# A change to a kernel

A Trainium2 kernel in raw Bass. Each change is traced through the code before it is run; then its result is given, and at the end why.

## The inputs

The reference program's inputs, by name, type and shape:

~~~text
x: float32 [4, 512, 128]
ctx_1024: float32 [4, 32, 128]
L0_xattn_Wq: float32 [128, 128]
L0_xattn_Wk: float32 [128, 128]
L0_xattn_Wv: float32 [128, 128]
L0_xattn_gru_wih: float32 [384, 128]
L0_xattn_gru_whh: float32 [384, 128]
L0_xattn_gru_bih: float32 [384]
L0_xattn_gru_bhh: float32 [384]
L0_xattn_slot_norm_w: float32 [128]
L0_xattn_input_norm_w: float32 [128]
L0_ffn_Wg: float32 [128, 8]
L0_ffn_W1: float32 [8, 128, 512]
L0_ffn_W2: float32 [8, 512, 128]
~~~

## The kernel

This version passes the check below. Parts that the changes do not touch are left out, as marked.

~~~python
import concourse.bass as bass
from concourse import mybir
from contextlib import ExitStack
def slot_attention_and_switch_ffn(
    nc: bass.Bass,
    x: bass.AP,
    ctx_in: bass.AP,
    Wq: bass.AP,
    Wk: bass.AP,
    Wv: bass.AP,
    wih: bass.AP,
    whh: bass.AP,
# ... lines 13 to 20 left out
):
# ... lines 22 to 26 left out
    AX = mybir.AxisListType.X
    P = 128
    B, N, D = x.shape
    M = ctx_in.shape[1]
    G3 = wih.shape[0]
    E = Wg.shape[1]
    H = W1.shape[2]
    CAP = N // E
    NG = 2
    BG = B // NG
    C = N // P
    CG = BG * C
    J = H // P
    NP = E // 2
    KG = BG * M
    NH = N // 2
    HS = [(hf, i) for hf in range(2) for i in range(BG)]
    SQ = 32
    NB = NH // SQ
    ITERS = 3
    HALVES = ITERS * NG
    EPS_RMS = 1e-6
# ... lines 49 to 55 stand in the diff
        def sb(name, shape, dt=f32):
            return ctx.enter_context(nc.sbuf_tensor(name, shape, dt))
        def sem(name):
            return ctx.enter_context(nc.semaphore(name))
        def sems(name, n):
            return [sem(f"{name}{i}") for i in range(n)]
        x_tok = sb("x_tok", [P, B * C, D])
        xn_tok = sb("xn_tok", [P, B * C, D])
        xT = sb("xT", [P, B, N])
        h = sb("h", [P, B, N])
        h2 = sb("h2", [P, B, N])
        Wq_t = sb("Wq_t", [P, D])
# ... lines 68 to 75 left out
        Wg_c = sb("Wg_c", [P, E])
# ... lines 77 to 82 left out
        VW = [sb(f"VW{b}", [P, G3]) for b in range(B)]
        W1_t = sb("W1_t", [P, E, H])
        W2_t = sb("W2_t", [P, E, J, D])
# ... lines 86 to 88 left out
        mean_w = sb("mean_w", [P, M])
        fold = sb("fold", [P, P])
        tri = sb("tri", [P, P], bf16)
# ... lines 92 to 98 stand in the diff
        rstd = sb("rstd", [P, B * C])
        gelu_one = sb("gelu_one", [P, 1])
        nmr = sb("nmr", [P, B * C])
        ssq = sb("ssq", [P, 1])
        rho_c = sb("rho_c", [P, 1])
        mse = [sb(f"mse{g}", [P, NB]) for g in range(NG)]
        rho = [sb(f"rho{g}", [P, NB]) for g in range(NG)]
        rhoT = [sb(f"rhoT{g}", [P, NH]) for g in range(NG)]
        sc = [sb(f"sc{g}", [P, NH]) for g in range(NG)]
        smax = [sb(f"smax{g}", [P, 1]) for g in range(NG)]
        nmax = [sb(f"nmax{g}", [P, 1]) for g in range(NG)]
# ... lines 110 to 127 left out
        lg = sb("lg", [P, B * C, E])
        lmax = sb("lmax", [P, B * C])
        lex = sb("lex", [P, B * C, E])
        lsum = sb("lsum", [P, B * C])
        gate = sb("gate", [P, B * C])
        first = sb("first", [P, B * C, E])
        fmax = sb("fmax", [P, B * C])
        mask = sb("mask", [P, B * C, E], bf16)
        mpos = sb("mpos", [P, B * C, E])
# ... lines 137 to 139 left out
        slot = sb("slot", [P, B * C])
        slot_r = sb("slot_r", [P, B * C], f32r)
        x_hi = sb("x_hi", [P, B * C, D], f32r)
        x_lo = sb("x_lo", [P, B * C, D], f32r)
        disp = sb("disp", [P, 2, C, N], f32r)
        comb = [sb(f"comb{k}", [P, B, N], f32r) for k in range(2)]
        y_hi = sb("y_hi", [P, 2, B, D], f32r)
        y_lo = sb("y_lo", [P, 2, B, D], f32r)
# ... lines 148 to 154 stand in the diff
        res = h
        ps = ctx.enter_context(nc.psum_tensor("ps", [P, 8, N], f32))
        bank = [ps[:, i, :] for i in range(8)]
        gate_bank = [ps[:, 2 * i:2 * i + 2, :] for i in range(BG)]
        RV = [a[:, :, 0:NH] for a in gate_bank]
        HV = [a[:, :, NH:N] for a in gate_bank]
# ... lines 161 to 169 stand in the diff
        vw_bank = [bank[1], bank[6], bank[5], bank[0]]
# ... lines 171 to 177 stand in the diff
        bn_set = sem("bn_set")
        w1_in, w2_in = sem("w1_ld"), sem("w2_ld")
        out_done = sem("out_done")
        pool_set, dve_set, fold_set = (sem(n) for n in ("pool_set", "dve_set", "fold_set"))
        xstat, xmv, xrstd, xnorm, xnT, hinit, xTp, xTc = (
            sem(n) for n in ("xstat", "xmv", "xrstd", "xnorm", "xnT", "hinit", "xTp", "xTc"))
        cssq, crho, cnorm, wtr, wtr_c, kv_p, kv_c, m_p, m_c, vw_p, vw_c, hb_set = (
            sem(n) for n in ("cssq", "crho", "cnorm", "wtr", "wtr_c", "kv_p", "kv_c", "m_p", "m_c", "vw_p", "vw_c", "hb_set"))
        names = ["h_ready", "sq", "ms", "msT", "mse", "rho", "rhoT", "smax", "nmax", "exp", "einv",
# ... lines 187 to 199 stand in the diff
        def halves(a):
            return a.rearrange("p (f n) -> p f n", f=2)
        @block.sync
        def _(sp):
            def load_x(b):
                sp.dma_start(x_tok[:, b * C:(b + 1) * C, :],
# ... lines 206 to 208 left out
            sp.dma_start(Wq_t[:, :], Wq).then_inc(wq_in, 16)
            sp.dma_start(whh_t[:, :, :], whh.rearrange("(a p) d -> p a d", p=P)).then_inc(whh_in, 16)
            sp.dma_start(bias_rows[0:3, :], bih.rearrange("(a d) -> a d", d=D)).then_inc(bias_in, 16)
            sp.dma_start(bias_rows[3:6, :], bhh.rearrange("(a d) -> a d", d=D)).then_inc(bias_in, 16)
            sp.dma_start(Wg_t[:, :], Wg).then_inc(wg_in, 16)
            sp.dma_start(wih_t[:, :, :], wih.rearrange("(a p) d -> p a d", p=P)).then_inc(wih_in, 16)
            load_x(2)
            load_x(3)
            sp.wait_ge(bn_set, 1)
            for k in range(2):
                sp.dma_start(bn_rows[k * M:k * M + 1, :],
                             bhh[2 * D:G3].rearrange("(a d) -> a d", d=D)).then_inc(bn_in, 16)
            sp.wait_ge(wih_in, 16)
# ... lines 222 to 228 stand in the diff
        @block.gpsimd
        def _(pool):
            nc.gpsimd.memset(ident[:, :], 0.0).then_inc(pool_set, 1)
            nc.gpsimd.memset(tri[:, :], 1.0).then_inc(pool_set, 1)
            pool.wait_ge(pool_set, 2)
            nc.gpsimd.affine_select(out=ident[:, :], in_=ident[:, :], compare_op=ALU.not_equal, fill=1.0,
                                    base=0, pattern=[[-1, P]], channel_multiplier=1).then_inc(pool_set, 1)
            nc.gpsimd.affine_select(out=tri[:, :], in_=tri[:, :], compare_op=ALU.is_gt, fill=0.0,
                                    base=0, pattern=[[1, P]], channel_multiplier=-1).then_inc(pool_set, 1)
            nc.gpsimd.iota(slot_iota[:, :], [[1, N]], base=0, channel_multiplier=0,
# ... lines 239 to 245 stand in the diff
            nc.gpsimd.tensor_scalar(rho_c[:, :], ssq[:, :], 1.0 / D, EPS_RMS, ALU.mult, ALU.add).then_inc(crho, 1)
            pool.wait_ge(crho, 1)
            nc.gpsimd.tensor_tensor(rho_c[:, :], rho_c[:, :], mhalf[:, 0:1], ALU.pow).then_inc(crho, 1)
            def x_rstd(b):
                cs = slice(b * C, (b + 1) * C)
                pool.wait_ge(xmv, (b + 1) * C)
                nc.gpsimd.tensor_scalar(rstd[:, cs], mv[:, cs, 1], 1.0, EPS_LN, ALU.mult, ALU.add).then_inc(xrstd, 1)
                pool.wait_ge(xrstd, 2 * b + 1)
                nc.gpsimd.tensor_tensor(rstd[:, cs], rstd[:, cs], mhalf[:, 0:C], ALU.pow).then_inc(xrstd, 1)
# ... lines 255 to 270 left out
            def z_scale(g, i, t):
                s, b, k = S[g], batch(g, i), BG * t + i + 1
                pool.wait_ge(s["tz"], k)
                nc.gpsimd.tensor_scalar(d_b[:, b, :], z_b[:, b, :], 0.5, 0.5, ALU.mult, ALU.add).then_inc(s["z"], 1)
            def z_times(g, i, t):
                s, b, k = S[g], batch(g, i), BG * t + i + 1
                pool.wait_ge(s["z"], k)
                nc.gpsimd.tensor_tensor(d_b[:, b, :], d_b[:, b, :], h[:, b, :], ALU.mult).then_inc(s["zh"], 1)
            def x2_rstd(b):
                cs = slice(b * C, (b + 1) * C)
                pool.wait_ge(x2mv, (b + 1) * C)
# ... lines 282 to 299 stand in the diff
            for half in range(HALVES - 1):
                t, g = divmod(half, NG)
                ot, og = divmod(half + 1, NG)
# ... lines 303 to 306 left out
                z_times(g, 1, t)
            t, g = ITERS - 1, NG - 1
            z_scale(g, 0, t)
# ... lines 310 to 323 stand in the diff
            act.dma_start(norm_rows[0:1, :], slot_w.rearrange("(a d) -> a d", d=D)).then_inc(norms_in, 16)
            act.dma_start(norm_rows[1:2, :], input_w.rearrange("(a d) -> a d", d=D)).then_inc(norms_in, 16)
            act.dma_start(Wk_t[:, :], Wk).then_inc(wkv_in, 16)
            act.dma_start(Wv_t[:, :], Wv).then_inc(wkv_in, 16)
            act.wait_ge(pool_set, 4)
            nc.scalar.activation(ident_r[:, :], ident[:, :], ACT.Copy)
            def x_out(b):
                act.wait_ge(xTp, b + 1)
                nc.scalar.activation(xT[:, b, :], (x_bank[b] if b < 2 else late_x_bank[b - 2])[:, :],
                                     ACT.Copy).then_inc(xTc, 1)
# ... lines 334 to 367 left out
            def reset(g, i, t):
                s, b, k = S[g], batch(g, i), BG * t + i + 1
                act.wait_ge(s["rh"], k)
                nc.scalar.activation(halves(r_b[:, b, :]), RV[i], ACT.Tanh, bias=half_b[:, 0:1],
                                     scale=0.5).then_inc(s["tr"], 1)
            def update(g, i, t):
                s, b, k = S[g], batch(g, i), BG * t + i + 1
                act.wait_ge(s["zp"], k)
                nc.scalar.activation(halves(z_b[:, b, :]), ZV[i], ACT.Tanh, bias=half_b[:, 1:2],
                                     scale=0.5).then_inc(s["tz"], 1)
            def candidate(g, i, t):
                s, b, k = S[g], batch(g, i), BG * t + i + 1
                act.wait_ge(s["xn"], k)
                nc.scalar.activation(halves(n_b[:, b, :]), HV[i], ACT.Tanh, bias=cols[:, 2:3]).then_inc(s["n"], 1)
            def x2_out(b):
                cs = slice(b * C, (b + 1) * C)
                act.wait_ge(x2P, b + 1)
                nc.scalar.activation(x2_tok[:, cs, :], back2_bank[b][:, :].rearrange("p (c d) -> p c d", d=D),
                                     ACT.Copy).then_inc(x2c, 1)
            def x2_norm(b):
                act.wait_ge(x2nm, b + 1)
                for c in range(b * C, (b + 1) * C):
                    nc.scalar.activation(xln[:, c, :], x2_tok[:, c, :], ACT.Identity, bias=nmr[:, c:c + 1],
# ... lines 391 to 404 stand in the diff
                                     ACT.Copy).then_inc(xeC, 1)
            def rows_out(b):
                act.wait_ge(srP, b + 1)
                nc.scalar.activation(srow[:, b, :], row_bank[b][:, :], ACT.Copy).then_inc(srC, 1)
            def gelu_table():
                act.wait_ge(dve_set, 3)
                nc.scalar.activation(gelu_one[:, :], mhalf[:, 0:1], ACT.Gelu_apprx_tanh)
# ... lines 412 to 424 left out
            for half in range(HALVES - 1):
# ... lines 426 to 431 left out
                candidate(g, 0, t)
                candidate(g, 1, t)
                exps(og, ot)
                if t + 1 < ITERS:
                    square(g, 0, t + 1)
                    square(g, 1, t + 1)
            t, g = ITERS - 1, NG - 1
            reset(g, 0, t)
            reset(g, 1, t)
# ... lines 441 to 498 stand in the diff
            v.memset(mean_w[:, :], 1.0 / D).then_inc(dve_set, 1)
            v.memset(ones_b[:, :], 1.0).then_inc(dve_set, 1)
            v.memset(mhalf[:, :], -0.5).then_inc(dve_set, 1)
# ... lines 502 to 504 left out
            v.tensor_scalar(center[:, :], ident[:, :], -1.0 / D, None, ALU.add).then_inc(dve_set, 1)
            dve.wait_ge(ctx_in_s, 16)
            v.tensor_tensor_reduce(out=ctx_sq[:, :], in0=ctx_t[:, :], in1=ctx_t[:, :], scale=1.0, scalar=0.0,
                                   op0=ALU.mult, op1=ALU.add, accum_out=ssq[:, 0:1]).then_inc(cssq, 1)
# ... lines 509 to 594 left out
            def weigh_n(g, i, t):
                s, b, k = S[g], batch(g, i), BG * t + i + 1
                dve.wait_ge(s["tz"], k)
                dve.wait_ge(s["n"], k)
                v.scalar_tensor_tensor(out=n_b[:, b, :], in0=z_b[:, b, :], scalar=-1.0, in1=n_b[:, b, :],
                                       op0=ALU.add, op1=ALU.mult).then_inc(s["c"], 1)
# ... lines 601 to 606 left out
            def final_x(b):
                g, i = b // BG, b % BG
                dve.wait_ge(xTc, b + 1)
                dve.wait_ge(S[g]["h_ready"], BG * ITERS + i + 1)
                v.tensor_tensor(xT[:, b, :], xT[:, b, :], h[:, b, :], ALU.add).then_inc(x2T, 1)
# ... lines 612 to 616 left out
            def half_bn():
# ... lines 618 to 620 left out
                v.scalar_tensor_tensor(out=bn_half[M:2 * M, :], in0=bn_rows[M:2 * M, :], scalar=0.5,
                                       in1=bn_half[M:2 * M, :].bitcast(f32), op0=ALU.mult,
                                       op1=ALU.subtract).then_inc(bn_set, 1)
            def x2_stats(b):
                dve.wait_ge(x2c, b + 1)
                for c in range(b * C, (b + 1) * C):
                    v.bn_stats(stats[:, c, :], x2_tok[:, c, :]).then_inc(x2st, 1)
                for c in range(b * C, (b + 1) * C):
                    dve.wait_ge(x2st, c + 1)
                    v.bn_aggr(mv[:, c, :], stats[:, c, :]).then_inc(x2mv, 1)
            def x2_shift(b):
                cs = slice(b * C, (b + 1) * C)
# ... lines 633 to 643 stand in the diff
                v.tensor_tensor(x_lo[:, cs, :], xln[:, cs, :], x_hi[:, cs, :].bitcast(f32),
# ... lines 645 to 694 stand in the diff
            x_stats(2)
            x_stats(3)
            spread_rho(0, 0)
# ... lines 698 to 706 left out
            for half in range(HALVES - 1):
# ... lines 708 to 714 left out
                weigh_n(g, 0, t)
                weigh_n(g, 1, t)
# ... lines 717 to 720 left out
                spread_inv(og, ot)
                attention(og, ot)
                if t + 1 < ITERS:
# ... lines 724 to 790 stand in the diff
            tr = nc.tensor.transpose
            pe.wait_ge(pool_set, 4)
            def x_T(b):
# ... lines 794 to 796 left out
                to = x_bank[b] if b < 2 else late_x_bank[b - 2]
                for c in range(C):
                    last = tr(to[:, c * P:(c + 1) * P], x_tok[:, b * C + c, :], ident[:, :])
                last.then_inc(xTp, 1)
            def norm_T(b):
# ... lines 802 to 808 left out
                for c in range(C):
                    last = tr(x_bank[b][:, c * P:(c + 1) * P], xn_tok[:, b * C + c, :], ident[:, :])
# ... lines 811 to 891 left out
            def slots_n(g, i, t):
                s, b = S[g], batch(g, i)
                for hf in range(2):
                    mm(HV[i][:, hf, :], bn_half[:, :], one_r[:, :].broadcast_to([P, NH]), start=False, stop=False,
                       skip_group_check=True)
                for hf in range(2):
                    last = mm(HV[i][:, hf, :], whhT[:, 2 * P:3 * P], h[:, b, hf * NH:(hf + 1) * NH], start=False,
                              stop=False, skip_group_check=True)
                last.then_inc(s["hn"], 1)
            def slots_z(g, i, t):
# ... lines 902 to 913 left out
                for hf in range(2):
                    mm(ZV[i][:, hf, :], whhT[:, P:2 * P], h[:, b, hf * NH:(hf + 1) * NH], start=True, stop=False,
                       skip_group_check=True)
            def attn_gate(g, i, gate, to):
                b = batch(g, i)
                for hf in range(2):
                    p = hf * KG + i * M
                    last = mm(to[:, hf, :], VW[b][p:p + M, gate * P:(gate + 1) * P], attn[g][p:p + M, :],
                              start=False, stop=True, skip_group_check=True)
                return last
            def attn_r(g, t):
                pe.wait_ge(S[g]["attn"], t + 1)
                for i in range(BG):
                    attn_gate(g, i, 0, RV[i]).then_inc(S[g]["rh"], 1)
            def attn_z(g, t):
                for i in range(BG):
                    attn_gate(g, i, 1, ZV[i]).then_inc(S[g]["zp"], 1)
            def attn_n(g, t):
                pe.wait_ge(S[g]["q"], BG * (t + 1))
# ... lines 933 to 985 stand in the diff
            pe.wait_ge(m_c, 3)
            pe.wait_ge(kv_c, 2)
            def wih_T():
                pe.wait_ge(wih_in, 16)
                for a in range(3):
                    last = tr(bank[2][:, a * P:(a + 1) * P], wih_t[:, a, :], ident[:, :])
                last.then_inc(wtr, 1)
# ... lines 993 to 1017 left out
            for half in range(HALVES - 1):
# ... lines 1019 to 1031 left out
                if t + 1 < ITERS:
                    scores(g, t + 1)
                    mean_squares(g, t + 1)
            t, g = ITERS - 1, NG - 1
            attn_r(g, t)
            slots_z(g, 0, t)
            attn_z(g, t)
            attn_n(g, t)
            x2_back(0)
# ... lines 1041 to 1119 stand in the diff
def kernel(**inputs):
    import numpy as _np
    import concourse.bacc as _bacc
# ... lines 1123 to 1135 left out
~~~

## The check

Each version is built for the chip and then run in the instruction-level simulator with its race detector on. The run must end, and the outputs must be finite and agree with the reference within bounds. A version can fail by a data race, a semaphore race, a deadlock, NaN or inf, wrong values, a read of memory that it has not written, or a refusal by the build. The simulator fills memory that was never written with NaN and refuses most reads of bytes that still belong to an earlier tile.

## Change 1, to the kernel above

~~~diff
--- before.py
+++ after.py
@@ -49,7 +49,7 @@
     EPS_ATT = 1e-6
     EPS_LN = 1e-5
     SCALE = float(D) ** -0.5
-    DVE_HOT = [4, 4, 3, 3]
+    STEPS = NG * NP
     DROPPED = 1024.0
     ctx = ExitStack()
     with ctx:
@@ -92,7 +92,7 @@
         ones_b = sb("ones_b", [P, P], bf16)
         slot_iota = sb("slot_iota", [P, N])
         pair_iota = sb("pair_iota", [P, NP])
-        rev = sb("rev", [P, C, E])
+        rev = sb("rev", [P, CG, E])
         mhalf = sb("mhalf", [P, B * C])
         stats = sb("stats", [P, B * C, 6])
         mv = sb("mv", [P, B * C, 2])
@@ -148,7 +148,7 @@
         x2_tok = xn_tok
         xln = x_tok
         srow = q_b
-        hid = [a[:, :, :].rearrange("p b n -> p (b n)").rearrange("p (e j s) -> p e j s", e=2, j=J)
+        hid = [a[:, 0:BG, :].rearrange("p b n -> p (b n)").rearrange("p (e j s) -> p e j s", e=2, j=J)
                for a in (r_b, z_b)]
         xe = h2[:, :, :].rearrange("p b n -> p (b n)").rearrange("p (e b c) -> p e b c", e=E, b=B)
         oT = d_b
@@ -161,9 +161,10 @@
         ZV = [ps[:, 2 * (BG + i):2 * (BG + i) + 2, 0:NH] for i in range(BG)]
         sc_ps, ms_ps = bank[4][:, NH:N], bank[5][:, NH:N]
         sum_ps, den_ps = bank[6][:, NH:NH + 1], bank[7][:, NH:N]
-        tok_bank = [bank[0], bank[1], bank[4], bank[5]]
-        back2_bank = [bank[4], bank[5], bank[6], bank[7]]
-        row_bank = [bank[0], bank[1], bank[4], bank[5]]
+        acc_bank = [bank[4], bank[5]]
+        back2_bank = [bank[4], bank[5], bank[0], bank[1]]
+        choice_bank = [bank[6], bank[0]]
+        row_bank = [bank[4], bank[5], bank[0], bank[1]]
         disp_bank = [bank[2], bank[3], bank[0], bank[1]]
         x_bank = [bank[6], bank[7], bank[2], bank[3]]
         late_x_bank = [bank[1], bank[0]]
@@ -171,7 +172,7 @@
         VW_ORDER = [0, 3, 1, 2]
         hid_bank = [bank[2], bank[3]]
         y_bank = [bank[6], bank[7]]
-        back_bank = [bank[2], bank[3], bank[6], bank[7]]
+        back_bank = [bank[0], bank[1], bank[2], bank[3]]
         x_in = sems("x_in", B)
         ctx_in_s, wkv_in, wq_in, wih_in, whh_in = (sem(n) for n in ("ctx_ld", "wkv_ld", "wq_ld", "wih_ld", "whh_ld"))
         norms_in, bias_in, bn_in, wg_in = sem("norms_ld"), sem("bias_ld"), sem("bn_ld"), sem("wg_ld")
@@ -187,13 +188,13 @@
                  "den", "denT", "denc", "deni", "rdT", "attn", "omax", "fmx", "fold",
                  "rh", "xn", "zp", "tr", "hn", "q", "tz", "z", "zh", "n", "c"]
         S = [{k: sem(f"{k}_{'AB'[g]}") for k in names} for g in range(NG)]
-        x2T, x2P, x2st, x2mv, x2rs, x2nm, x2ln, x2lv, x2c, xhi, xlo, xlv = (
-            sem(n) for n in ("x2T", "x2P", "x2st", "x2mv", "x2rs", "x2nm", "x2ln", "x2lv", "x2c", "xhi", "xlo", "xlv"))
-        lgP, lmx, dl, gl, lx, ls, gt, fi, fm, mk, posP, pl, dspP = (
-            sem(n) for n in ("lgP", "lmx", "dl", "gl", "lx", "ls", "gt", "fi", "fm", "mk", "posP", "pl", "dspP"))
-        dsp, xeP, xeC, srP, srC, cmb, hidP, hidC, yP, yh, yl, accP, oTs, backP, go, fin = (
+        x2T, x2P, x2st, x2mv, x2rs, x2nm, x2ln, x2c, xhi, xlv = (
+            sem(n) for n in ("x2T", "x2P", "x2st", "x2mv", "x2rs", "x2nm", "x2ln", "x2c", "xhi", "xlv"))
+        lgP, lmx, dl, gl, lx, ls, gt, fi, fm, mk, posP, pl = (
+            sem(n) for n in ("lgP", "lmx", "dl", "gl", "lx", "ls", "gt", "fi", "fm", "mk", "posP", "pl"))
+        dsp, xeP, xeC, srP, srC, cmb, hidP, hidC, yP, yh, yl, accP, accD, oTs, oTv, backP, go, fin = (
             sem(n) for n in ("dsp", "xeP", "xeC", "srP", "srC", "cmb", "hidP", "hidC", "yP", "yh", "yl",
-                             "accP", "oTs", "backP", "go", "fin"))
+                             "accP", "accD", "oTs", "oTv", "backP", "go", "fin"))
         block = ctx.enter_context(nc.Block())
         def batch(g, i):
             return BG * g + i
@@ -222,7 +223,7 @@
             sp.dma_start(W1_t[:, :, :], W1.rearrange("e d h -> d e h")).then_inc(w1_in, 16)
             sp.dma_start(W2_t[:, :, :, :], W2.rearrange("e (j p) d -> p e j d", p=P)).then_inc(w2_in, 16)
             for b in range(B):
-                sp.wait_ge(fin, (C, 2 * C, 2 * C + 1, 2 * C + 2)[b])
+                sp.wait_ge(fin, (C, 2 * C, 3 * C, 3 * C + 1)[b])
                 sp.dma_start(out[b].rearrange("(c p) d -> p c d", p=P),
                              res[:, b, :].rearrange("p (c d) -> p c d", d=D)).then_inc(out_done, 16)
             sp.wait_ge(out_done, 16 * B)
@@ -239,7 +240,7 @@
                            allow_small_or_imprecise_dtypes=True).then_inc(pool_set, 1)
             nc.gpsimd.iota(pair_iota[:, :], [[P, NP]], base=0, channel_multiplier=1,
                            allow_small_or_imprecise_dtypes=True).then_inc(pool_set, 1)
-            nc.gpsimd.iota(rev[:, :, :], [[0, C], [-1, E]], base=E, channel_multiplier=0,
+            nc.gpsimd.iota(rev[:, :, :], [[0, CG], [-1, E]], base=E, channel_multiplier=0,
                            allow_small_or_imprecise_dtypes=True).then_inc(pool_set, 1)
             pool.wait_ge(dve_set, 3)
             pool.wait_ge(cssq, 1)
@@ -282,18 +283,6 @@
                 nc.gpsimd.tensor_scalar(rstd[:, cs], mv[:, cs, 1], 1.0, EPS_LN, ALU.mult, ALU.add).then_inc(x2rs, 1)
                 pool.wait_ge(x2rs, 2 * b + 1)
                 nc.gpsimd.tensor_tensor(rstd[:, cs], rstd[:, cs], mhalf[:, 0:C], ALU.pow).then_inc(x2rs, 1)
-            def dispatch_hot(b):
-                pool.wait_ge(pl, 6 * b + 5)
-                if b >= 2:
-                    pool.wait_ge(xeP, b - 1)
-                for c in range(DVE_HOT[b], C):
-                    nc.gpsimd.tensor_scalar(disp[:, b % 2, c, :], slot_iota[:, :], slot[:, b * C + c:b * C + c + 1],
-                                            None, ALU.is_equal).then_inc(dspP, 1)
-            def x_low(b):
-                cs = slice(b * C, (b + 1) * C)
-                pool.wait_ge(xhi, b + 1)
-                nc.gpsimd.tensor_tensor(x_lo[:, cs, :], xln[:, cs, :], x_hi[:, cs, :].bitcast(f32),
-                                        ALU.subtract).then_inc(xlo, 1)
             rho_step(0, 0)
             x_rstd(2)
             x_rstd(3)
@@ -310,14 +299,8 @@
             z_times(g, 0, t)
             z_scale(g, 1, t)
             z_times(g, 1, t)
-            x2_rstd(0)
-            x2_rstd(1)
-            x_low(0)
-            x_low(1)
-            x2_rstd(2)
-            x2_rstd(3)
-            dispatch_hot(2)
-            dispatch_hot(3)
+            for b in range(B):
+                x2_rstd(b)
         @block.scalar
         def _(act):
             act.dma_start(ctx_t[:, :], ctx_in.rearrange("b m d -> (b m) d")).then_inc(ctx_in_s, 16)
@@ -391,14 +374,12 @@
                                          scale=rstd[:, c:c + 1]).then_inc(x2ln, 1)
             def x_high(b):
                 cs = slice(b * C, (b + 1) * C)
-                if b < 2:
-                    act.wait_ge(x2ln, (b + 1) * C)
-                else:
-                    act.wait_ge(x2lv, (b - 1) * C)
+                act.wait_ge(x2ln, (b + 1) * C)
                 nc.scalar.activation(x_hi[:, cs, :], xln[:, cs, :], ACT.Copy).then_inc(xhi, 1)
-            def gate_exp():
-                act.wait_ge(gl, 1)
-                nc.scalar.activation(lex[:, :, :], lg[:, :, :], ACT.Exp).then_inc(lx, 1)
+            def gate_exp(g):
+                cs = slice(g * CG, (g + 1) * CG)
+                act.wait_ge(gl, g + 1)
+                nc.scalar.activation(lex[:, cs, :], lg[:, cs, :], ACT.Exp).then_inc(lx, 1)
             def dispatched_out(b):
                 act.wait_ge(xeP, b + 1)
                 nc.scalar.activation(xe[:, :, b, :], disp_bank[b][:, :].rearrange("p (e c) -> p e c", c=CAP),
@@ -441,58 +422,73 @@
             update(g, 0, t)
             update(g, 1, t)
             candidate(g, 0, t)
+            candidate(g, 1, t)
             x2_out(0)
-            candidate(g, 1, t)
             x2_out(1)
             x2_norm(0)
             x_high(0)
             x2_norm(1)
             x_high(1)
-            x2_out(2)
+            gate_exp(0)
+            gelu_table()
+            dispatched_out(0)
+            dispatched_out(1)
+            def gelu(s):
+                if s == 1:
+                    act.wait_ge(S[1]["zh"], BG * ITERS)
+                if s >= 2:
+                    act.wait_ge(yP, s - 1)
+                for e in range(2):
+                    act.wait_ge(hidP, 2 * s + e + 1)
+                    nc.scalar.activation(hid[s % 2][:, e, :, :],
+                                         hid_bank[e][:, :].rearrange("p (j s) -> p j s", j=J),
+                                         ACT.Gelu_apprx_tanh).then_inc(hidC, 1)
+            def y_high(s):
+                act.wait_ge(yP, s + 1)
+                if s >= 2:
+                    act.wait_ge(accP, s - 1)
+                nc.scalar.activation(y_hi[:, s % 2, 0:BG, :],
+                                     y_bank[s % 2][:, 0:BG * D].rearrange("p (b d) -> p b d", d=D),
+                                     ACT.Copy).then_inc(yh, 1)
+            def summed_out(b):
+                act.wait_ge(accD, b + 1)
+                nc.scalar.activation(oT[:, b, :], acc_bank[b % BG][:, :], ACT.Copy).then_inc(oTs, 1)
+            gelu(0)
             rows_out(0)
             rows_out(1)
+            x2_out(2)
             x2_out(3)
+            gelu(1)
+            y_high(0)
+            x2_norm(2)
+            gelu(2)
             x_high(2)
+            x2_norm(3)
             x_high(3)
-            dispatched_out(0)
-            dispatched_out(1)
+            y_high(1)
+            gelu(3)
+            dispatched_out(2)
+            y_high(2)
+            dispatched_out(3)
+            y_high(3)
             rows_out(2)
-            gate_exp()
-            dispatched_out(2)
-            gelu_table()
-            dispatched_out(3)
             rows_out(3)
-            def gelu(k):
-                for e in range(2):
-                    for half in range(2):
-                        n = (2 * k + e) * 2 + half
-                        act.wait_ge(hidP, n + 1)
-                        dst = hid[k % 2][:, e, 2 * half:2 * half + 2, :]
-                        if k >= 2:
-                            act.wait_ge(yP, k - 1)
-                        nc.scalar.activation(dst, hid_bank[half][:, :].rearrange("p (a s) -> p a s", s=B * CAP),
-                                             ACT.Gelu_apprx_tanh).then_inc(hidC, 1)
-            def y_high(k):
-                act.wait_ge(yP, k + 1)
-                if k >= 2:
-                    act.wait_ge(accP, k - 1)
-                nc.scalar.activation(y_hi[:, k % 2, :, :], y_bank[k % 2][:, :].rearrange("p (b d) -> p b d", d=D),
-                                     ACT.Copy).then_inc(yh, 1)
-            gelu(0)
-            for k in range(NP):
-                if k + 1 < NP:
-                    gelu(k + 1)
-                y_high(k)
-            for b in range(B):
-                act.wait_ge(accP, NP - 1 + b + 1)
-                nc.scalar.activation(oT[:, b, :], tok_bank[b][:, :], ACT.Copy).then_inc(oTs, 1)
-            act.wait_ge(gt, 1)
-            for b in range(2, B):
-                act.wait_ge(backP, b + 1)
-                for c in range(C):
-                    n = b * C + c
-                    nc.scalar.activation(oT[:, b, c * P:(c + 1) * P], back_bank[b][:, c * P:(c + 1) * P], ACT.Copy,
-                                         scale=gate[:, n:n + 1]).then_inc(go, 1)
+            gelu(4)
+            summed_out(0)
+            summed_out(1)
+            for s in range(NP, STEPS):
+                if s + 1 < STEPS:
+                    gelu(s + 1)
+                else:
+                    gate_exp(1)
+                y_high(s)
+            summed_out(2)
+            act.wait_ge(gt, 2)
+            act.wait_ge(backP, B)
+            for c in range(C):
+                n = (B - 1) * C + c
+                nc.scalar.activation(oT[:, B - 1, c * P:(c + 1) * P], back_bank[B - 1][:, c * P:(c + 1) * P],
+                                     ACT.Copy, scale=gate[:, n:n + 1]).then_inc(go, 1)
         @block.vector
         def _(dve):
             v = nc.vector
@@ -633,11 +629,6 @@
                 dve.wait_ge(x2rs, 2 * b + 2)
                 v.scalar_tensor_tensor(out=nmr[:, cs], in0=mv[:, cs, 0], scalar=-1.0, in1=rstd[:, cs],
                                        op0=ALU.mult, op1=ALU.mult).then_inc(x2nm, 1)
-            def x2_norm(b):
-                dve.wait_ge(x2rs, 2 * b + 2)
-                for c in range(b * C, (b + 1) * C):
-                    v.tensor_scalar(xln[:, c, :], x2_tok[:, c, :], mv[:, c, 0:1], rstd[:, c:c + 1],
-                                    ALU.subtract, ALU.mult).then_inc(x2lv, 1)
             def x_low(b):
                 cs = slice(b * C, (b + 1) * C)
                 dve.wait_ge(xhi, b + 1)
@@ -645,50 +636,52 @@
                                 ALU.subtract).then_inc(xlv, 1)
             def wide(a, cs):
                 return a[:, cs].unsqueeze(2).broadcast_to([P, cs.stop - cs.start, E])
-            def choose(b):
-                cs = slice(b * C, (b + 1) * C)
-                logits = back2_bank[b][:, 0:C * E].rearrange("p (c e) -> p c e", e=E)
-                dve.wait_ge(lgP, b + 1)
-                v.reduce_max(lmax[:, cs], logits, AX).then_inc(lmx, 1)
-                dve.wait_ge(lmx, b + 1)
-                v.tensor_tensor(lg[:, cs, :], logits, wide(lmax, cs), ALU.subtract).then_inc(dl, 1)
-                dve.wait_ge(dl, b + 1)
+            def choices(g):
+                return choice_bank[g][:, 0:CG * E].rearrange("p (c e) -> p c e", e=E)
+            def choose(g):
+                cs = slice(g * CG, (g + 1) * CG)
+                dve.wait_ge(lgP, BG * (g + 1))
+                v.reduce_max(lmax[:, cs], choices(g), AX).then_inc(lmx, 1)
+                dve.wait_ge(lmx, g + 1)
+                v.tensor_tensor(lg[:, cs, :], choices(g), wide(lmax, cs), ALU.subtract).then_inc(dl, 1)
+                dve.wait_ge(dl, g + 1)
                 v.scalar_tensor_tensor(out=first[:, cs, :], in0=lg[:, cs, :], scalar=0.0, in1=rev[:, :, :],
                                        op0=ALU.is_ge, op1=ALU.mult).then_inc(fi, 1)
-                dve.wait_ge(fi, b + 1)
+                dve.wait_ge(fi, g + 1)
                 v.reduce_max(fmax[:, cs], first[:, cs, :], AX).then_inc(fm, 1)
-                dve.wait_ge(fm, b + 1)
+                dve.wait_ge(fm, g + 1)
                 v.tensor_tensor(mask[:, cs, :], first[:, cs, :], wide(fmax, cs), ALU.is_equal).then_inc(mk, 1)
-            def place(b):
-                cs = slice(b * C, (b + 1) * C)
-                dve.wait_ge(posP, b + 1)
-                v.tensor_tensor(mpos[:, cs, :], back2_bank[b][:, 0:C * E].rearrange("p (c e) -> p c e", e=E),
-                                mask[:, cs, :], ALU.mult).then_inc(pl, 1)
-                dve.wait_ge(pl, 6 * b + 1)
+            def place(g):
+                cs = slice(g * CG, (g + 1) * CG)
+                dve.wait_ge(posP, g + 1)
+                v.tensor_tensor(mpos[:, cs, :], choices(g), mask[:, cs, :], ALU.mult).then_inc(pl, 1)
+                dve.wait_ge(pl, 6 * g + 1)
                 v.reduce_sum(posr[:, cs], mpos[:, cs, :], AX).then_inc(pl, 1)
-                dve.wait_ge(pl, 6 * b + 2)
+                dve.wait_ge(pl, 6 * g + 2)
                 v.tensor_scalar(over[:, cs], posr[:, cs], float(CAP), DROPPED, ALU.is_ge, ALU.mult).then_inc(pl, 1)
                 v.scalar_tensor_tensor(out=slot0[:, cs], in0=fmax[:, cs], scalar=-float(CAP), in1=posr[:, cs],
                                        op0=ALU.mult, op1=ALU.add).then_inc(pl, 1)
-                dve.wait_ge(pl, 6 * b + 4)
+                dve.wait_ge(pl, 6 * g + 4)
                 v.scalar_tensor_tensor(out=slot[:, cs], in0=slot0[:, cs], scalar=float(CAP * E), in1=over[:, cs],
                                        op0=ALU.add, op1=ALU.add).then_inc(pl, 1)
-                dve.wait_ge(pl, 6 * b + 5)
+                dve.wait_ge(pl, 6 * g + 5)
                 v.tensor_copy(slot_r[:, cs], slot[:, cs]).then_inc(pl, 1)
             def dispatch_hot(b):
                 if b >= 2:
                     dve.wait_ge(xeP, b - 1)
-                for c in range(DVE_HOT[b]):
+                for c in range(C):
                     v.tensor_scalar(disp[:, b % 2, c, :], slot_iota[:, :], slot[:, b * C + c:b * C + c + 1], None,
                                     ALU.is_equal).then_inc(dsp, 1)
-            def scale_logits():
-                dve.wait_ge(x2rs, 2 * B)
-                v.tensor_tensor(lg[:, :, :], lg[:, :, :], wide(rstd, slice(0, B * C)), ALU.mult).then_inc(gl, 1)
-            def gates():
-                dve.wait_ge(lx, 1)
-                v.reduce_sum(lsum[:, :], lex[:, :, :], AX).then_inc(ls, 1)
-                dve.wait_ge(ls, 1)
-                v.reciprocal(gate[:, :], lsum[:, :]).then_inc(gt, 1)
+            def scale_logits(g):
+                cs = slice(g * CG, (g + 1) * CG)
+                dve.wait_ge(x2rs, 2 * BG * (g + 1))
+                v.tensor_tensor(lg[:, cs, :], lg[:, cs, :], wide(rstd, cs), ALU.mult).then_inc(gl, 1)
+            def gates(g):
+                cs = slice(g * CG, (g + 1) * CG)
+                dve.wait_ge(lx, g + 1)
+                v.reduce_sum(lsum[:, cs], lex[:, cs, :], AX).then_inc(ls, 1)
+                dve.wait_ge(ls, g + 1)
+                v.reciprocal(gate[:, cs], lsum[:, cs]).then_inc(gt, 1)
             half_biases()
             half_bn()
             squares(0, 0)
@@ -724,67 +717,87 @@
                     squares(g, t + 1)
             t, g = ITERS - 1, NG - 1
             final_x(0)
+            final_x(1)
             reset_hn(g, 0, t)
             reset_hn(g, 1, t)
-            final_x(1)
+            weigh_n(g, 0, t)
             x2_stats(0)
-            weigh_n(g, 0, t)
+            x2_stats(1)
             choose(0)
+            x2_shift(0)
+            x2_shift(1)
+            weigh_n(g, 1, t)
+            place(0)
+            dispatch_hot(0)
+            x_low(0)
+            dispatch_hot(1)
+            scale_logits(0)
+            x_low(1)
             new_slots(g, 0, t)
             final_x(2)
-            weigh_n(g, 1, t)
-            x2_shift(0)
-            x2_stats(1)
             new_slots(g, 1, t)
-            choose(1)
             final_x(3)
-            place(0)
-            x2_shift(1)
-            place(1)
-            dispatch_hot(0)
-            x2_stats(2)
-            choose(2)
-            dispatch_hot(1)
-            x2_stats(3)
-            x2_norm(2)
-            place(2)
-            choose(3)
-            dispatch_hot(2)
-            x_low(2)
-            x2_norm(3)
-            scale_logits()
-            place(3)
-            dispatch_hot(3)
-            x_low(3)
-            gates()
-            def combine_hot(k):
-                if k >= 2:
-                    dve.wait_ge(accP, k - 1)
-                for b in range(B):
+            gates(0)
+            def combine_hot(s):
+                if s >= 2:
+                    dve.wait_ge(accP, s - 1)
+                g, k = divmod(s, NP)
+                for b in range(BG * g, BG * (g + 1)):
                     dve.wait_ge(srC, b + 1)
-                    v.tensor_scalar(comb[k % 2][:, b, :], srow[:, b, :], pair_iota[:, k:k + 1], None,
+                    v.tensor_scalar(comb[s % 2][:, b, :], srow[:, b, :], pair_iota[:, k:k + 1], None,
                                     ALU.is_equal).then_inc(cmb, 1)
-            def y_low(k):
-                dve.wait_ge(yh, k + 1)
-                if k >= 2:
-                    dve.wait_ge(accP, k - 1)
-                v.tensor_tensor(y_lo[:, k % 2, :, :], y_bank[k % 2][:, :].rearrange("p (b d) -> p b d", d=D),
-                                y_hi[:, k % 2, :, :].bitcast(f32), ALU.subtract).then_inc(yl, 1)
-            for k in range(NP):
-                combine_hot(k)
-                y_low(k)
-            dve.wait_ge(gt, 1)
-            for b in range(2):
+            def y_low(s):
+                dve.wait_ge(yh, s + 1)
+                if s >= 2:
+                    dve.wait_ge(accP, s - 1)
+                v.tensor_tensor(y_lo[:, s % 2, 0:BG, :],
+                                y_bank[s % 2][:, 0:BG * D].rearrange("p (b d) -> p b d", d=D),
+                                y_hi[:, s % 2, 0:BG, :].bitcast(f32), ALU.subtract).then_inc(yl, 1)
+            def gated_out(b):
                 dve.wait_ge(backP, b + 1)
                 for c in range(C):
                     n = b * C + c
                     v.scalar_tensor_tensor(out=res[:, b, c * D:(c + 1) * D], in0=back_bank[b][:, c * D:(c + 1) * D],
                                            scalar=gate[:, n:n + 1], in1=x2_tok[:, n, :],
                                            op0=ALU.mult, op1=ALU.add).then_inc(fin, 1)
-            for b in range(2, B):
-                dve.wait_ge(go, (b - 1) * C)
-                v.tensor_tensor(res[:, b, :], oT[:, b, :],
-                                x2_tok[:, b * C:(b + 1) * C, :].rearrange("p c d -> p (c d)"), ALU.add).then_inc(fin, 1)
+            combine_hot(0)
+            x2_stats(2)
+            x2_stats(3)
+            choose(1)
+            x2_shift(2)
+            x2_shift(3)
+            y_low(0)
+            combine_hot(1)
+            place(1)
+            dispatch_hot(2)
+            x_low(2)
+            y_low(1)
+            combine_hot(2)
+            dispatch_hot(3)
+            x_low(3)
+            scale_logits(1)
+            y_low(2)
+            combine_hot(3)
+            y_low(3)
+            combine_hot(4)
+            y_low(4)
+            combine_hot(5)
+            dve.wait_ge(gt, 1)
+            gated_out(0)
+            gated_out(1)
+            y_low(5)
+            combine_hot(6)
+            y_low(6)
+            combine_hot(7)
+            y_low(7)
+            gates(1)
+            dve.wait_ge(accD, B)
+            v.tensor_copy(oT[:, B - 1, :], acc_bank[BG - 1][:, :]).then_inc(oTv, 1)
+            dve.wait_ge(gt, 2)
+            gated_out(B - 2)
+            dve.wait_ge(go, C)
+            v.tensor_tensor(res[:, B - 1, :], oT[:, B - 1, :],
+                            x2_tok[:, (B - 1) * C:B * C, :].rearrange("p c d -> p (c d)"), ALU.add).then_inc(fin, 1)
         @block.tensor
         def _(pe):
             mm = nc.tensor.matmul
@@ -933,53 +946,52 @@
                 for i in range(BG):
                     attn_gate(g, i, 2, HV[i]).then_inc(S[g]["xn"], 1)
             def x2_back(b):
-                pe.wait_ge(S[1]["tz"], BG * (ITERS - 1) + (1 if b < 2 else 2))
+                if b < 2:
+                    pe.wait_ge(S[1]["tz"], BG * (ITERS - 1) + 1)
                 pe.wait_ge(x2T, b + 1)
                 for c in range(C):
                     last = tr(back2_bank[b][:, c * P:(c + 1) * P], xT[:, b, c * P:(c + 1) * P], ident[:, :])
                 last.then_inc(x2P, 1)
             def logits(b):
-                pe.wait_ge(x2c, b + 1)
+                g, i = divmod(b, BG)
+                if g == 0:
+                    pe.wait_ge(S[1]["tz"], BG * ITERS)
+                else:
+                    pe.wait_ge(x2c, BG + 1)
                 for c in range(C):
-                    last = mm(back2_bank[b][:, c * E:(c + 1) * E], xT[:, b, c * P:(c + 1) * P], Wg_c[:, :],
-                              start=True, stop=True)
+                    last = mm(choice_bank[g][:, (i * C + c) * E:(i * C + c + 1) * E], xT[:, b, c * P:(c + 1) * P],
+                              Wg_c[:, :], start=True, stop=True)
                 last.then_inc(lgP, 1)
-            def positions(b):
-                pe.wait_ge(mk, b + 1)
+            def positions(g):
+                pe.wait_ge(mk, g + 1)
+                to = choice_bank[g][:, 0:CG * E].rearrange("p (b c) -> p b c", b=BG)
+                of = mask[:, g * CG:(g + 1) * CG, :].rearrange("p (b c) e -> p b (c e)", b=BG)
                 for k in range(1, C):
-                    mm(back2_bank[b][:, k * E:C * E], ones_b[:, :],
-                       mask[:, b * C:(b + 1) * C - k, :].rearrange("p c e -> p (c e)"), start=(k == 1),
+                    mm(to[:, :, k * E:C * E], ones_b[:, :], of[:, :, 0:(C - k) * E], start=(k == 1),
                        stop=False, skip_group_check=True)
-                mm(back2_bank[b][:, 0:C * E], tri[:, :],
-                   mask[:, b * C:(b + 1) * C, :].rearrange("p c e -> p (c e)"),
-                   start=False, stop=True, skip_group_check=True).then_inc(posP, 1)
+                mm(to, tri[:, :], of, start=False, stop=True, skip_group_check=True).then_inc(posP, 1)
             def slot_rows(b):
-                pe.wait_ge(pl, 6 * b + 6)
-                if b < 2:
-                    pe.wait_ge(S[1]["n"], BG * (ITERS - 1) + 1)
+                g = b // BG
+                pe.wait_ge(pl, 6 * g + 6)
+                if g == 0:
+                    pe.wait_ge(x2c, BG)
+                else:
+                    pe.wait_ge(xeC, B)
                 for c in range(C):
                     last = mm(row_bank[b][:, c * P:(c + 1) * P],
                               slot_r[:, b * C + c:b * C + c + 1].broadcast_to([P, P]),
                               ident_r[:, :], start=True, stop=True)
                 last.then_inc(srP, 1)
             def dispatch(b):
-                if b < 2:
+                if b < BG:
                     pe.wait_ge(S[1]["n"], BG * ITERS)
                 else:
-                    pe.wait_ge(srC, b - 1)
+                    pe.wait_ge(x2c, B)
                 for part in (x_hi, x_lo):
-                    if part is x_hi:
-                        pe.wait_ge(xhi, b + 1)
-                    elif b < 2:
-                        pe.wait_ge(xlo, b + 1)
-                    else:
-                        pe.wait_ge(xlv, b - 1)
+                    pe.wait_ge(xhi if part is x_hi else xlv, b + 1)
                     for c in range(C):
                         if part is x_hi:
-                            if c < DVE_HOT[b]:
-                                pe.wait_ge(dsp, sum(DVE_HOT[:b]) + c + 1)
-                            else:
-                                pe.wait_ge(dspP, b * C - sum(DVE_HOT[:b]) + c - DVE_HOT[b] + 1)
+                            pe.wait_ge(dsp, b * C + c + 1)
                         last = mm(disp_bank[b][:, :], part[:, b * C + c, :], disp[:, b % 2, c, :],
                                   start=(c == 0 and part is x_hi), stop=(c == C - 1 and part is x_lo))
                 last.then_inc(xeP, 1)
@@ -1041,79 +1053,102 @@
             x2_back(1)
             logits(0)
             logits(1)
-            x2_back(2)
             positions(0)
-            positions(1)
-            x2_back(3)
             slot_rows(0)
             slot_rows(1)
-            logits(2)
             dispatch(0)
-            logits(3)
-            positions(2)
             dispatch(1)
-            positions(3)
-            slot_rows(2)
-            dispatch(2)
-            dispatch(3)
-            slot_rows(3)
-            def up(k):
+            def up(s):
+                g, k = divmod(s, NP)
                 for e in range(2):
                     ex_ = 2 * k + e
-                    rhs = xe[:, ex_, :, :].rearrange("p b c -> p (b c)")
-                    for half in range(2):
-                        n = 2 * ex_ + half
-                        if n >= 2:
-                            pe.wait_ge(hidC, n - 1)
-                        for a in range(2):
-                            j = 2 * half + a
-                            last = mm(hid_bank[half][:, a * B * CAP:(a + 1) * B * CAP],
-                                      W1_t[:, ex_, j * P:(j + 1) * P], rhs, start=True, stop=True)
-                        last.then_inc(hidP, 1)
-            def down(k):
-                if k == 0:
-                    pe.wait_ge(srC, B)
-                pe.wait_ge(hidC, 4 * (k + 1))
-                if k >= 2:
-                    pe.wait_ge(yl, k - 1)
-                for b in range(B):
+                    n = 2 * s + e
+                    if n >= 2:
+                        pe.wait_ge(hidC, n - 1)
+                    rhs = xe[:, ex_, BG * g:BG * (g + 1), :].rearrange("p b c -> p (b c)")
+                    for j in range(J):
+                        last = mm(hid_bank[e][:, j * BG * CAP:(j + 1) * BG * CAP],
+                                  W1_t[:, ex_, j * P:(j + 1) * P], rhs, start=True, stop=True)
+                    last.then_inc(hidP, 1)
+            def down(s):
+                k = s % NP
+                pe.wait_ge(hidC, 2 * (s + 1))
+                if s >= 2:
+                    pe.wait_ge(yl, s - 1)
+                for i in range(BG):
                     for j in range(J):
                         for e in range(2):
-                            last = mm(y_bank[k % 2][e * CAP:(e + 1) * CAP, b * D:(b + 1) * D],
-                                      hid[k % 2][:, e, j, b * CAP:(b + 1) * CAP], W2_t[:, 2 * k + e, j, :],
+                            last = mm(y_bank[s % 2][e * CAP:(e + 1) * CAP, i * D:(i + 1) * D],
+                                      hid[s % 2][:, e, j, i * CAP:(i + 1) * CAP], W2_t[:, 2 * k + e, j, :],
                                       start=(j == 0), stop=(j == J - 1))
                 last.then_inc(yP, 1)
-            def combine_batch(k, b):
-                pe.wait_ge(yl, k + 1)
-                pe.wait_ge(cmb, k * B + b + 1)
-                for part in (y_hi, y_lo):
-                    last = mm(tok_bank[b][:, :], part[:, k % 2, b, :], comb[k % 2][:, b, :],
-                              start=(k == 0 and part is y_hi), stop=(k == NP - 1 and part is y_lo))
-                if k == NP - 1 or b == B - 1:
-                    last.then_inc(accP, 1)
-            pe.wait_ge(w1_in, 16)
-            pe.wait_ge(w2_in, 16)
-            pe.wait_ge(xeC, B)
-            pe.wait_ge(srC, 2)
-            up(0)
-            for k in range(NP):
-                if k + 1 < NP:
-                    up(k + 1)
-                down(k)
-                if k > 0:
-                    for b in range(B):
-                        combine_batch(k - 1, b)
+            def combine(s):
+                g, k = divmod(s, NP)
+                pe.wait_ge(yl, s + 1)
+                if g > 0 and k == 0:
+                    pe.wait_ge(oTs, BG * g)
+                for i in range(BG):
+                    pe.wait_ge(cmb, BG * s + i + 1)
+                    for part in (y_hi, y_lo):
+                        last = mm(acc_bank[i][:, :], part[:, s % 2, i, :], comb[s % 2][:, BG * g + i, :],
+                                  start=(k == 0 and part is y_hi), stop=(k == NP - 1 and part is y_lo))
+                    if k == NP - 1:
+                        last.then_inc(accD, 1)
+                    elif i == BG - 1:
+                        last.then_inc(accP, 1)
+                if k == NP - 1:
+                    pe.wait_ge(accD, BG * (g + 1))
+                    pe.sem_inc(accP, 1)
             def back(b):
-                pe.wait_ge(oTs, b + 1)
+                if b == B - 1:
+                    pe.wait_ge(oTv, 1)
+                else:
+                    pe.wait_ge(oTs, b + 1)
+                if b < BG:
+                    pe.wait_ge(srC, B)
                 for c in range(C):
                     last = tr(back_bank[b][:, c * P:(c + 1) * P], oT[:, b, c * P:(c + 1) * P], ident[:, :])
                 last.then_inc(backP, 1)
-            combine_batch(NP - 1, 0)
-            combine_batch(NP - 1, 1)
-            for b in range(B):
-                if b + 2 < B:
-                    combine_batch(NP - 1, b + 2)
-                back(b)
+            pe.wait_ge(w1_in, 16)
+            pe.wait_ge(w2_in, 16)
+            pe.wait_ge(xeC, BG)
+            up(0)
+            x2_back(2)
+            x2_back(3)
+            up(1)
+            logits(2)
+            logits(3)
+            down(0)
+            up(2)
+            positions(1)
+            down(1)
+            combine(0)
+            up(3)
+            dispatch(2)
+            down(2)
+            combine(1)
+            dispatch(3)
+            down(3)
+            combine(2)
+            slot_rows(2)
+            slot_rows(3)
+            up(4)
+            combine(3)
+            up(5)
+            down(4)
+            back(0)
+            back(1)
+            up(6)
+            down(5)
+            combine(4)
+            up(7)
+            down(6)
+            combine(5)
+            down(7)
+            combine(6)
+            combine(7)
+            back(2)
+            back(3)
 _INS = ["x", "ctx_1024", "L0_xattn_Wq", "L0_xattn_Wk", "L0_xattn_Wv", "L0_xattn_gru_wih", "L0_xattn_gru_whh",
         "L0_xattn_gru_bih", "L0_xattn_gru_bhh", "L0_xattn_slot_norm_w", "L0_xattn_input_norm_w",
         "L0_ffn_Wg", "L0_ffn_W1", "L0_ffn_W2"]
~~~

### Trace

**Step 1. Hunks in order.**
- `DVE_HOT` goes and `STEPS = NG * NP` comes in. `rev` grows to [P, CG, E]. `hid` becomes views of `r_b[:, 0:BG]` and `z_b[:, 0:BG]`.
- Bank lists: acc 4,5; back2 4,5,0,1; choice 6,0; row 4,5,0,1; back 0,1,2,3. The disp (2,3,0,1), hid (2,3) and y (6,7) lists stay.
- Semaphores: `xlo`, `x2lv`, `dspP` removed; `accD`, `oTv` added.
- SP: the `fin` thresholds become C, 2C, 3C, 3C+1.
- Pool loses `dispatch_hot` and `x_low`, and runs `x2_rstd` for four batches.
- ACT, DVE and PE tails are rewritten: routing per group, FFN per step s = 0..7.

**Step 2. Shapes.** The calls reach `combine(7)`, so STEPS=8, NP=4, E=8, with NG=BG=2 and B=4. A bank holds N=512 fp32, so C=4, CG=8, CAP=64. `hid` has 2·512 = 1024 = 2·J·128 columns, which gives J=4. `up` fills 4·128 = 512 columns, one bank. `down` writes columns 0..255 at partitions 0 or 64. `rev` holds 8..1 in each of eight rows, matching `lg[:, cs, :]`. `rev` grows by only 128 bytes per partition, so space needs no sum.

**Step 3. Do the first tail writes hit gate banks still in use?** `x2_back(0)` and `x2_back(1)` write banks 4,5 after tz≥5, when `update(1,0,2)` has read ZV[0]. `logits(0)` writes bank 6 after `pe.wait_ge(S[1]["tz"], BG * ITERS)`, so ZV[1] has been read. `slot_rows(0)` and `slot_rows(1)` reuse banks 4,5 after `x2c`≥2, both `x2_out` reads done. `dispatch(0)` takes bank 2 after n≥6. The dropped tz wait in `x2_back(2)` matters little: banks 0,1 were RV[0] and HV[0], and PE has already passed n≥6.

**Step 4. Joint positions.** The k=1 matmul has start=True, clears bank 6's written bits and covers columns 8..31 of each batch. k=2,3 add into columns 16..31 and 24..31. The `tri` matmul with start=False then overwrites columns 0..7, whose bits are clear, and adds elsewhere. Only one start occurs per group, so neither batch wipes the other; this is the zero-region rule of the Trainium skill's PSUM page. The logits beneath are consumed first: `mk` follows `fi`, which follows `dl`.

**Step 5. Bank 0's chain in group 1.** `x2_back(2)` writes it and `x2_out(2)` reads it. `logits(2)` waits x2c≥3, and `positions(1)` waits mk≥2. Could `dispatch(2)` overwrite positions before `place(1)` reads them? Its first matmul waits dsp≥9, incremented by `dispatch_hot(2)` after `place(1)` waited on pl 7, 8, 10 and 11. `slot_rows(2)` waits xeC≥4 and `back(0)` waits srC≥4. Bank 1 follows with x2c≥4, xeC≥4, srC≥4. No unordered pair appears.

**Step 6. Banks 2,3,6,7.** `up(0)` waits xeC≥2, so disp banks 2,3 have been read. Later `up` trips wait hidC≥n−1: n=2 needs 1, n=8 needs 7, n=15 needs 14, each the previous GELU of that bank. `down(0)` overwrites bank 6 after place(0), ordered through dsp and dispatch. `down(s)` for s≥2 waits yl≥s−1, and `y_low` itself follows `yh`, so both readers are finished and never share the bank. `back(2)` and `back(3)` use banks 2,3 after `down(7)` saw hidC≥16.

**Step 7. The accumulator counts.** `combine(0..2)` raise `accP` to 1..3. `combine(3)` raises `accD` twice, waits accD≥2, then `pe.sem_inc(accP, 1)` makes 4. Could that sequencer increment run ahead of a matmul? The PSUM page warns about trailing increments, but here the accD wait comes from the matmuls themselves. TensorE matmuls finish in order, so combine(2)'s increment has landed too. `combine(4..6)` give 5..7. Consumers wait accP≥s−1: s=2 needs 1, s=5 needs 4, s=7 needs 6. All name combine(s−2), protecting `comb`, `y_hi` and `y_lo`.

**Step 8. Banks 4,5 as accumulators.** combine(0) waits cmb≥1, then 2; each implies the matching `srC`, so row reads are over. `combine(4)` waits oTs≥2 before restarting. For the last group, accD≥3 frees bank 4 to ACT, and accD≥4 frees bank 5 to the DVE copy.

**Step 9. Aliases.** `gelu(0)` writes group 0's `r_b`, whose last DVE use precedes `dsp` on that queue. `gelu(1)` writes `z_b[:, 0:2]` and adds the Pool wait zh≥6. `srow` and `oT` batches 0,1 are group 0's, done with when used; batches 2,3 come after `new_slots`. ACT rewrites `oT[:, 3]` after backP≥4, once the transpose has read it. Bodies of `reset_hn` and `new_slots` are left out.

**Step 10. Deadlock, early part.** PE reaches `positions(0)` needing choose(0); DVE needs x2c≥2 and lgP≥2, both supplied. `x2_shift` needs Pool's rstd, which follows tz≥6. ACT `gate_exp(0)` needs `gl`, behind `x_low(0)`, whose xhi came earlier. `x_low(1)` needs xhi≥2, also earlier, so `dispatch(1)` finishes. `x2_back(2)` needs `final_x(2)`, which no later PE work blocks.

**Step 11. Deadlock, middle.** `up(1)` needs hidC 1,2 from gelu(0). `logits(2)` needs x2c≥3; ACT gets there after rows_out(1), already supplied. `choose(1)` precedes `y_low(0)` and needs lgP≥4, issued before down(0). `y_high(0)` needs down(0); `positions(1)` needs choose(1); `place(1)` then runs. `dispatch(2)` needs xlv≥3, from x_high(2) after gelu(2), fed by up(2). `combine_hot(2)` needs accP≥1 before `dispatch_hot(3)`, and combine(0) is earlier on PE. combine(2) needs yh≥3; ACT's preceding `dispatched_out(2)` has xeP≥3. `slot_rows(2)` needs dispatched_out(3), behind y_high(2) only.

**Step 12. Deadlock, end.** gelu(4) follows rows_out(3). summed_out(0) and summed_out(1) need accD 1,2 from combine(3), which waits yl≥4; y_high(3) was earlier. DVE's gated_out(0) needs back(0), after down(4), with yl≥3 only. gelu(6) needs up(6), gelu(7) up(7), y_high(7) down(7); `gate_exp(1)` needs gl≥2, long set. back(3) needs oTv, and DVE's copy needs accD≥4, already reached. `fin` totals 4, 8, 12, 13, matching SP.

**Step 13. Operands and names.** `x_high` now waits x2ln≥4(b+1), fed by ACT norms for all four batches. No printed line still uses a removed name. The two-input PSUM reads pair one PSUM tensor with an SBUF one. Pool touches no PSUM.

**Step 14. Weighing.** No fault was found. The riskiest access is the reuse of `y_hi`/`y_lo` at s=5 through the mixed `accP` count, closed by `pe.wait_ge(accD, BG * (g + 1))`. Next is bank 0 under `dispatch(2)`, closed by `pe.wait_ge(dsp, b * C + c + 1)`. The remaining risk lies in the left-out bodies and in the checker's view of `sem_inc`. The forecast is a pass.

Verdict before the run: it passes the check (chance of passing: 82 in 100).

### Result

The version passed the check. It also gave the right result on a Trainium2 chip.

## Why change 1 passed

A near version failed with a semaphore race:

~~~text
SemaphoreRace: PE (I-1922) waits for semaphore $237 oTs >= 3, which can be met by Activation (I-480) (incremented it to 3) and also by DVE (I-1071) (incremented it to 4): on hardware the wait may pass after either.
~~~

From that version to this one:

~~~diff
--- before.py
+++ after.py
@@ -193,7 +193,7 @@
         lgP, lmx, dl, gl, lx, ls, gt, fi, fm, mk, posP, pl = (
             sem(n) for n in ("lgP", "lmx", "dl", "gl", "lx", "ls", "gt", "fi", "fm", "mk", "posP", "pl"))
-        dsp, xeP, xeC, srP, srC, cmb, hidP, hidC, yP, yh, yl, accP, accD, oTs, backP, go, fin = (
+        dsp, xeP, xeC, srP, srC, cmb, hidP, hidC, yP, yh, yl, accP, accD, oTs, oTv, backP, go, fin = (
             sem(n) for n in ("dsp", "xeP", "xeC", "srP", "srC", "cmb", "hidP", "hidC", "yP", "yh", "yl",
-                             "accP", "accD", "oTs", "backP", "go", "fin"))
+                             "accP", "accD", "oTs", "oTv", "backP", "go", "fin"))
         block = ctx.enter_context(nc.Block())
         def batch(g, i):
@@ -793,5 +793,5 @@
             gates(1)
             dve.wait_ge(accD, B)
-            v.tensor_copy(oT[:, B - 1, :], acc_bank[BG - 1][:, :]).then_inc(oTs, 1)
+            v.tensor_copy(oT[:, B - 1, :], acc_bank[BG - 1][:, :]).then_inc(oTv, 1)
             dve.wait_ge(gt, 2)
             gated_out(B - 2)
@@ -1101,5 +1101,8 @@
                     pe.sem_inc(accP, 1)
             def back(b):
-                pe.wait_ge(oTs, b + 1)
+                if b == B - 1:
+                    pe.wait_ge(oTv, 1)
+                else:
+                    pe.wait_ge(oTs, b + 1)
                 if b < BG:
                     pe.wait_ge(srC, B)
~~~

It could most easily have broken at the last group's oT hand-over, where two engines fill two batches: ACT's `summed_out(2)` writes `oT[:, 2]`, and a DVE copy writes `oT[:, B - 1, :]`. In the near version both raised `oTs`. `summed_out(0)` and `summed_out(1)` bring it to 2. The third increment could then be ACT's, after accD≥3, or DVE's, after accD≥4; nothing orders those two. `back(2)` waits oTs≥3, so DVE's increment could meet it while `oT[:, 2]` is unwritten. The message says exactly this: ACT took `oTs` to 3, DVE to 4, and "on hardware the wait may pass after either".

This version gives DVE's copy its own semaphore, `.then_inc(oTv, 1)`, and `back` waits `oTv` for `b == B - 1`, else `oTs`. Every printed increment of `oTs` is now ACT's, in batch order: 1, 2, 3. So oTs≥3 means `summed_out(2)` has completed. The rule, that a wait must not be reachable through different unordered increments, comes from the check and the message.

`accP` also has two kinds of increment, matmul and `pe.sem_inc(accP, 1)`. Both are on PE, and `pe.wait_ge(accD, BG * (g + 1))` precedes the latter, so its count stays in order. The simulator passed; the chip result was reported separately.

The trace in hindsight. The forecast was right, but no step asked which engines raise `oTs`. Steps 8 and 12 reach accD and `oTv` without testing that race, so the deciding risk was closed only by the code.

Two steps overstate. Step 11, "behind y_high(2) only": `slot_rows(2)` also waits pl≥12, and `dispatched_out(3)` itself waits xeP≥4. Step 12, "with yl≥3 only": `down(4)` also waits hidC≥10, and `back(0)` waits oTs≥1 and srC≥4. Neither adds a cycle. Step 11 also skips a link twice: xlv≥3 is raised by DVE's `x_low(2)`, which waits for `x_high(2)`, and `combine(2)` itself waits yl≥3, which `y_low(2)` raises after yh≥3.

Step 7's accP count stands: 1..3, 4, then 5..7. Step 9 leans on left-out bodies. The pass settles the doubt about `sem_inc` for this check.

To carry over. When a change splits one job across two engines, list who increments each semaphore behind a counted wait; if two unordered engines can supply the same count, the wait does not show which buffer is ready.
